# Reordering of the per-step work on all four compute engines in the software-pipelined layer loop

A Trainium2 kernel in raw Bass, reviewed for correctness before it was run.

## The reference

~~~python
import numpy as np
import jax
import jax.numpy as jnp
def _softmax(x, axis=-1):
    return jax.nn.softmax(x, axis=axis)
def _gelu(x):
    return jax.nn.gelu(x, approximate=True)
def _silu(x):
    return jax.nn.silu(x)
def _sigmoid(x):
    return jax.nn.sigmoid(x)
def _layernorm(x, axis=-1, eps=1e-05):
    m = jnp.mean(x, axis=axis, keepdims=True)
    v = jnp.var(x, axis=axis, keepdims=True)
    return (x - m) / jnp.sqrt(v + eps)
def _scatter_add(tgt, idx, src, axis=0):
    return tgt.at[idx].add(src)
def _segment_sum(src, seg, n):
    return jax.ops.segment_sum(src, seg, n)
kernel_name = 'mk_sandwich_d1_jaxref_r8_123417'
def setup_inputs(seed: int=0):
    np.random.seed(seed)
    _w = jnp.asarray
    def _L0_attn_setup():
        import jax, jax.numpy as jnp
        import numpy as np
        EPS = 1e-08
        def rms_norm_multihead(x, weight):
            x32 = x.astype(jnp.float32)
            normed = x32 * jax.lax.rsqrt(jnp.mean(x32 * x32, axis=-1, keepdims=True) + EPS)
            return normed.astype(x.dtype) * weight
        key = jax.random.key(seed)
        k0, k1, k2 = jax.random.split(key, 3)
        B, L, D, H = (2, 128, 128, 16)
        d = D // H
        X = jax.random.normal(k0, (B, L, D), dtype=jnp.float32)
        Wq = jax.random.normal(k1, (D, D), dtype=jnp.float32) * 0.02
        Wv = jax.random.normal(k2, (D, D), dtype=jnp.float32) * 0.02
        q_norm_w = jnp.ones((H, d), dtype=jnp.float32)
        v_norm_w = jnp.ones((H, d), dtype=jnp.float32)
        return {'X': X, 'Wq': Wq, 'Wv': Wv, 'q_norm_w': q_norm_w, 'v_norm_w': v_norm_w}
    _L0_attn_in = _L0_attn_setup()
    def _L0_ffn_setup():
        import jax, jax.numpy as jnp
        import numpy as np
        DIM = 128
        DEPTH = 6
        HEADS = 16
        DIM_HEAD = 64
        WINDOW = 32
        INNER = HEADS * DIM_HEAD
        DIM_INNER = int(DIM * 4 * 2 / 3)
        QK_SCALE = 8.0
        def shift_tokens(t):
            a, s = jnp.split(t, 2, -1)
            s = jnp.pad(s, ((0, 0), (1, 0), (0, 0)))[:, :-1]
            return jnp.concatenate([a, s], -1)
        def l2norm(t):
            return t / jnp.maximum(jnp.linalg.norm(t, axis=-1, keepdims=True), 1e-12)
        def rotate_half(x):
            x1, x2 = jnp.split(x, 2, -1)
            return jnp.concatenate([-x2, x1], -1)
        def rotary_tables(n):
            half = jnp.arange(0, DIM_HEAD, 2, dtype=jnp.float32)
            inv_freq = 1.0 / 10000.0 ** (half / DIM_HEAD)
            t = jnp.arange(n, dtype=jnp.float32)
            freqs = t[:, None] * inv_freq[None, :]
            freqs = jnp.concatenate([freqs, freqs], -1)
            base_scale = (half + 0.4 * DIM_HEAD) / (1.4 * DIM_HEAD)
            power = (t - n // 2) / (WINDOW // 2)
            scale = base_scale[None, :] ** power[:, None]
            scale = jnp.concatenate([scale, scale], -1)
            return (freqs, scale)
        def local_attention(q, k, v):
            b, h, n, d = q.shape
            w = WINDOW
            nw = n // w
            bq = q.reshape(b, h, nw, w, d)
            bk = k.reshape(b, h, nw, w, d)
            bv = v.reshape(b, h, nw, w, d)
            def look(t):
                p = jnp.pad(t, ((0, 0), (0, 0), (1, 0), (0, 0), (0, 0)))
                return jnp.concatenate([p[:, :, :nw], p[:, :, 1:]], axis=3)
            bk2, bv2 = (look(bk), look(bv))
            seq = jnp.arange(n).reshape(nw, w)
            seq_p = jnp.pad(seq, ((1, 0), (0, 0)), constant_values=-1)
            jt = jnp.concatenate([seq_p[:nw], seq_p[1:]], axis=1)
            it = seq[:, :, None]
            jb = jt[:, None, :]
            mask = (it < jb) | (it > jb + w) | (jb == -1)
            sim = jnp.einsum('bhwie,bhwje->bhwij', bq, bk2) * QK_SCALE
            sim = jnp.where(mask, -jnp.finfo(sim.dtype).max, sim)
            attn = jax.nn.softmax(sim, -1)
            out = jnp.einsum('bhwij,bhwje->bhwie', attn, bv2)
            return out.reshape(b, h, n, d)
        def attn_layer(x, Wqkv, qs, ksc, Wo):
            b, n, _ = x.shape
            qkv = x @ Wqkv
            q, k, v = jnp.split(qkv, 3, -1)
            sh = lambda t: t.reshape(b, n, HEADS, DIM_HEAD).transpose(0, 2, 1, 3)
            q, k, v = (sh(q), sh(k), sh(v))
            q = l2norm(q) * qs
            k = l2norm(k) * ksc
            freqs, scale = rotary_tables(n)
            cos, sin = (jnp.cos(freqs), jnp.sin(freqs))
            q = q * cos * scale + rotate_half(q) * sin * scale
            inv = 1.0 / scale
            k = k * cos * inv + rotate_half(k) * sin * inv
            out = local_attention(q, k, v)
            out = out.transpose(0, 2, 1, 3).reshape(b, n, INNER)
            return out @ Wo
        def ffn_layer(x, g, bln, W1, b1, W2, b2):
            mu = x.mean(-1, keepdims=True)
            var = ((x - mu) ** 2).mean(-1, keepdims=True)
            xn = (x - mu) / jnp.sqrt(var + 1e-05) * g + bln
            hg = xn @ W1 + b1
            a, gate = jnp.split(hg, 2, -1)
            return a * jax.nn.gelu(gate, approximate=False) @ W2 + b2
        key = jax.random.key(seed)
        ks = jax.random.split(key, 8)
        B, N = (2, 256)
        init = lambda k, shape: jax.random.normal(k, shape, jnp.float32) * 0.02
        return {'x': jax.random.normal(ks[0], (B, N, DIM), jnp.float32), 'Wqkv': init(ks[1], (DEPTH, DIM, 3 * INNER)), 'q_scale': jnp.ones((DEPTH, DIM_HEAD), jnp.float32), 'k_scale': jnp.ones((DEPTH, DIM_HEAD), jnp.float32), 'Wo': init(ks[2], (DEPTH, INNER, DIM)), 'ln_g': jnp.ones((DEPTH, DIM), jnp.float32), 'ln_b': jnp.zeros((DEPTH, DIM), jnp.float32), 'W1': init(ks[3], (DEPTH, DIM, 2 * DIM_INNER)), 'b1': jnp.zeros((DEPTH, 2 * DIM_INNER), jnp.float32), 'W2': init(ks[4], (DEPTH, DIM_INNER, DIM)), 'b2': jnp.zeros((DEPTH, DIM), jnp.float32)}
    _L0_ffn_in = _L0_ffn_setup()
    _d = {'L0_attn_X': _L0_attn_in['X'], 'L0_attn_Wq': _L0_attn_in['Wq'], 'L0_attn_Wv': _L0_attn_in['Wv'], 'L0_attn_q_norm_w': _L0_attn_in['q_norm_w'], 'L0_attn_v_norm_w': _L0_attn_in['v_norm_w'], 'L0_ffn_Wqkv': _L0_ffn_in['Wqkv'], 'L0_ffn_q_scale': _L0_ffn_in['q_scale'], 'L0_ffn_k_scale': _L0_ffn_in['k_scale'], 'L0_ffn_Wo': _L0_ffn_in['Wo'], 'L0_ffn_ln_g': _L0_ffn_in['ln_g'], 'L0_ffn_ln_b': _L0_ffn_in['ln_b'], 'L0_ffn_W1': _L0_ffn_in['W1'], 'L0_ffn_b1': _L0_ffn_in['b1'], 'L0_ffn_W2': _L0_ffn_in['W2'], 'L0_ffn_b2': _L0_ffn_in['b2']}
    _x0 = _d['L0_attn_X']
    _d['L0_attn_X'] = jax.random.normal(jax.random.fold_in(jax.random.key(seed), 1), (2, 1024, 128), dtype=_x0.dtype)
    del _x0
    return _d
def reference(L0_attn_X, L0_attn_Wq, L0_attn_Wv, L0_attn_q_norm_w, L0_attn_v_norm_w, L0_ffn_Wqkv, L0_ffn_q_scale, L0_ffn_k_scale, L0_ffn_Wo, L0_ffn_ln_g, L0_ffn_ln_b, L0_ffn_W1, L0_ffn_b1, L0_ffn_W2, L0_ffn_b2):
    def _L0_attn_ref(X, Wq, Wv, q_norm_w, v_norm_w):
        import jax, jax.numpy as jnp
        import numpy as np
        EPS = 1e-08
        def rms_norm_multihead(x, weight):
            x32 = x.astype(jnp.float32)
            normed = x32 * jax.lax.rsqrt(jnp.mean(x32 * x32, axis=-1, keepdims=True) + EPS)
            return normed.astype(x.dtype) * weight
        B, L, D = X.shape
        H, d = q_norm_w.shape
        K = X.reshape(B, L, H, d)
        Q = rms_norm_multihead((X @ Wq.T).reshape(B, L, H, d), q_norm_w)
        V = rms_norm_multihead((X @ Wv.T).reshape(B, L, H, d), v_norm_w)
        W = jnp.cumsum(jnp.einsum('blhd,blhe->blhde', K, V), axis=1)
        out = jnp.einsum('blhd,blhde->blhe', Q, W).reshape(B, L, D)
        return out
    def _L0_ffn_ref(x, Wqkv, q_scale, k_scale, Wo, ln_g, ln_b, W1, b1, W2, b2):
        import jax, jax.numpy as jnp
        import numpy as np
        DIM = 128
        DEPTH = 6
        HEADS = 16
        DIM_HEAD = 64
        WINDOW = 32
        INNER = HEADS * DIM_HEAD
        DIM_INNER = int(DIM * 4 * 2 / 3)
        QK_SCALE = 8.0
        def shift_tokens(t):
            a, s = jnp.split(t, 2, -1)
            s = jnp.pad(s, ((0, 0), (1, 0), (0, 0)))[:, :-1]
            return jnp.concatenate([a, s], -1)
        def l2norm(t):
            return t / jnp.maximum(jnp.linalg.norm(t, axis=-1, keepdims=True), 1e-12)
        def rotate_half(x):
            x1, x2 = jnp.split(x, 2, -1)
            return jnp.concatenate([-x2, x1], -1)
        def rotary_tables(n):
            half = jnp.arange(0, DIM_HEAD, 2, dtype=jnp.float32)
            inv_freq = 1.0 / 10000.0 ** (half / DIM_HEAD)
            t = jnp.arange(n, dtype=jnp.float32)
            freqs = t[:, None] * inv_freq[None, :]
            freqs = jnp.concatenate([freqs, freqs], -1)
            base_scale = (half + 0.4 * DIM_HEAD) / (1.4 * DIM_HEAD)
            power = (t - n // 2) / (WINDOW // 2)
            scale = base_scale[None, :] ** power[:, None]
            scale = jnp.concatenate([scale, scale], -1)
            return (freqs, scale)
        def local_attention(q, k, v):
            b, h, n, d = q.shape
            w = WINDOW
            nw = n // w
            bq = q.reshape(b, h, nw, w, d)
            bk = k.reshape(b, h, nw, w, d)
            bv = v.reshape(b, h, nw, w, d)
            def look(t):
                p = jnp.pad(t, ((0, 0), (0, 0), (1, 0), (0, 0), (0, 0)))
                return jnp.concatenate([p[:, :, :nw], p[:, :, 1:]], axis=3)
            bk2, bv2 = (look(bk), look(bv))
            seq = jnp.arange(n).reshape(nw, w)
            seq_p = jnp.pad(seq, ((1, 0), (0, 0)), constant_values=-1)
            jt = jnp.concatenate([seq_p[:nw], seq_p[1:]], axis=1)
            it = seq[:, :, None]
            jb = jt[:, None, :]
            mask = (it < jb) | (it > jb + w) | (jb == -1)
            sim = jnp.einsum('bhwie,bhwje->bhwij', bq, bk2) * QK_SCALE
            sim = jnp.where(mask, -jnp.finfo(sim.dtype).max, sim)
            attn = jax.nn.softmax(sim, -1)
            out = jnp.einsum('bhwij,bhwje->bhwie', attn, bv2)
            return out.reshape(b, h, n, d)
        def attn_layer(x, Wqkv, qs, ksc, Wo):
            b, n, _ = x.shape
            qkv = x @ Wqkv
            q, k, v = jnp.split(qkv, 3, -1)
            sh = lambda t: t.reshape(b, n, HEADS, DIM_HEAD).transpose(0, 2, 1, 3)
            q, k, v = (sh(q), sh(k), sh(v))
            q = l2norm(q) * qs
            k = l2norm(k) * ksc
            freqs, scale = rotary_tables(n)
            cos, sin = (jnp.cos(freqs), jnp.sin(freqs))
            q = q * cos * scale + rotate_half(q) * sin * scale
            inv = 1.0 / scale
            k = k * cos * inv + rotate_half(k) * sin * inv
            out = local_attention(q, k, v)
            out = out.transpose(0, 2, 1, 3).reshape(b, n, INNER)
            return out @ Wo
        def ffn_layer(x, g, bln, W1, b1, W2, b2):
            mu = x.mean(-1, keepdims=True)
            var = ((x - mu) ** 2).mean(-1, keepdims=True)
            xn = (x - mu) / jnp.sqrt(var + 1e-05) * g + bln
            hg = xn @ W1 + b1
            a, gate = jnp.split(hg, 2, -1)
            return a * jax.nn.gelu(gate, approximate=False) @ W2 + b2
        for i in range(DEPTH):
            x = attn_layer(shift_tokens(x), Wqkv[i], q_scale[i], k_scale[i], Wo[i]) + x
            x = ffn_layer(shift_tokens(x), ln_g[i], ln_b[i], W1[i], b1[i], W2[i], b2[i]) + x
        return x
    x = L0_attn_X
    x = x + _layernorm(_L0_attn_ref(_layernorm(x, axis=-1), L0_attn_Wq, L0_attn_Wv, L0_attn_q_norm_w, L0_attn_v_norm_w), axis=-1)
    x = x + _layernorm(_L0_ffn_ref(_layernorm(x, axis=-1), L0_ffn_Wqkv, L0_ffn_q_scale, L0_ffn_k_scale, L0_ffn_Wo, L0_ffn_ln_g, L0_ffn_ln_b, L0_ffn_W1, L0_ffn_b1, L0_ffn_W2, L0_ffn_b2), axis=-1)
    return x
_drawn_inputs = setup_inputs
def setup_inputs(seed=0):
    import zlib
    import numpy as np
    out = dict(_drawn_inputs(seed))
    spreads = {'L0_attn_q_norm_w': (1.0, 0.2),
     'L0_attn_v_norm_w': (1.0, 0.2),
     'L0_ffn_q_scale': (1.0, 0.6),
     'L0_ffn_k_scale': (1.0, 0.6),
     'L0_ffn_ln_g': (1.0, 0.6),
     'L0_ffn_ln_b': (0.0, 0.8),
     'L0_ffn_b1': (0.0, 0.8),
     'L0_ffn_b2': (0.0, 0.346)}
    factors = {'L0_ffn_W1': 4.488, 'L0_ffn_W2': 4.424}
    for name, (base, spread) in spreads.items():
        noise = np.random.default_rng([zlib.crc32(name.encode()), seed]).standard_normal(out[name].shape)
        drawn = base * np.exp(spread * noise) if base else spread * noise
        out[name] = jnp.asarray(drawn.astype(out[name].dtype))
    for name, factor in factors.items():
        out[name] = (out[name] * factor).astype(out[name].dtype)
    return out
~~~

## The kernel before

This version passed the check below.

Parts that the change does not touch are left out, as marked.

~~~python
from contextlib import ExitStack
import concourse.bass as bass
from concourse import mybir
ALU = mybir.AluOpType
ACT = mybir.ActivationFunctionType
AX = mybir.AxisListType
F32 = mybir.dt.float32
I32 = mybir.dt.int32
P = 128
LAYERS = 6
BATCH, SEQ = 2, 1024
BPB = SEQ // P
NB = BATCH * BPB
STEPS = LAYERS * NB
HEADS, DH = 16, 64
INNER = HEADS * DH
FT = INNER // P
WIN = 32
NW = P // WIN
FF = 341
FFT = [(0, 128), (128, 128), (256, FF - 256)]
LH, LD = 16, 8
SPREADS = 16 * 2 * (NW + 1)
MASKED = -4e37
SCORE_SCALE = 8.0
ROOTS = 2 * HEADS + 1
NEWTON = 3
ROOT_OPS = 3 + 3 * NEWTON
GUESS = float(0x5f3759df - 2 ** 22 - 2 ** 30)
# ... lines 30 to 34 left out
def build(nc, x_in, wqv_in, lin_w_in, wqkv_in, scales_in, wo_in, w1_in, b1_in, w2_in, cols_in,
          square_in, head_in, window_in, rope_in, out):
    with ExitStack() as ctx:
        def sb(name, shape, stack=ctx):
            return stack.enter_context(nc.sbuf_tensor(name, shape, F32))
        def sem(name, stack=ctx):
            return stack.enter_context(nc.semaphore(name))
        x1 = sb("x1", [P, NB, P])
        xT = sb("xT", [P, NB * P])
        square = sb("square", [P, 4, P])
        eps = sb("eps", [P, 2])
        ident, mean_w, causal, head_blocks = (square[:, k, :] for k in range(4))
        linear_attention(nc, ctx, x_in, wqv_in, lin_w_in, square_in, head_in, x1, xT, square, eps)
        layers(nc, ctx, wqkv_in, scales_in, wo_in, w1_in, b1_in, w2_in, cols_in, window_in, rope_in,
               xT, ident, mean_w, eps)
        last_norm(nc, ctx, x1, xT, ident, eps, out)
class Norm:
    def __init__(self, nc, ctx, tag, eps):
        self.eps = eps
        def sb(name, shape):
            return ctx.enter_context(nc.sbuf_tensor(f"{tag}_{name}", shape, F32))
        def sem(name):
            return ctx.enter_context(nc.semaphore(f"{tag}_{name}"))
# ... lines 58 to 74 left out
    def scalar(self, act, k, dst):
        act.wait_ge(self.centered, k)
        act.activation(self.sq[:, :, :], dst, ACT.Square).then_inc(self.squared, 1)
        act.wait_ge(self.varsum, k)
        act.activation(self.std[:, :], self.var[:, :], ACT.Sqrt, scale=1.0 / P, bias=self.eps)\
           .then_inc(self.rooted, 1)
def linear_attention(nc, outer, x_in, wqv_in, lin_w_in, square_in, head_in, x1, xT, square, eps):
    ident, _, causal, head_blocks = (square[:, k, :] for k in range(4))
    HALF = NB // 2
    NH2 = 2 * LH
    with ExitStack() as ctx:
        def sb(name, shape):
            return ctx.enter_context(nc.sbuf_tensor(name, shape, F32))
        def sem(name):
            return ctx.enter_context(nc.semaphore(name))
# ... lines 90 to 109 left out
        ps = ctx.enter_context(nc.psum_tensor("ps_lin", [P, 4096], F32))
# ... lines 111 to 123 left out
        x1_summed, xT_done, eps_set = sem("x1_summed"), sem("xT_done"), sem("eps_set")
        norm = Norm(nc, ctx, "ln", eps[:, 0:1])
        block = ctx.enter_context(nc.Block())
        @block.sync
        def _(sp):
            sp.dma_start(x[:, :, :], x_in.rearrange("(n p) d -> p n d", p=P)).then_inc(x_loaded, 16)
            sp.dma_start(square[:, :, :], square_in).then_inc(c_loaded, 16)
            sp.dma_start(head_of[:, :], head_in).then_inc(c_loaded, 16)
            sp.dma_start(wqv[:, :], wqv_in).then_inc(w_loaded, 16)
            sp.dma_start(lin_w[:, :], lin_w_in.partition_broadcast(P)).then_inc(w_loaded, 16)
        @block.tensor
        def _(pe):
# ... lines 136 to 172 left out
            def pair(i, last=False):
                for u in range(2):
                    pe.wait_ge(causal_cut, i + u + 1)
                    if last and u:
                        pe.wait_ge(out_copied, NB - 1)
                    else:
# ... lines 179 to 188 left out
        def _(act):
# ... lines 190 to 193 left out
            for g, src in enumerate((psb, psa)):
# ... lines 195 to 197 left out
                act.wait_ge(qv_summed, g + 1)
                act.activation(qvstd[:, :], qvss[:, :], ACT.Sqrt, scale=1.0 / LD, bias=eps[:, 1:2])\
                   .then_inc(qv_rooted, 1)
            act.wait_ge(qsT_done, 1)
# ... lines 202 to 211 left out
            def pair(i, last=False):
                for u in range(2):
                    n = i + u
                    act.wait_ge(out_done, n + 1)
                    act.activation(o[:, bass.ds(n, 1), :].rearrange("p a d -> p (a d)"), ps_out, ACT.Copy)\
                       .then_inc(out_copied, 1)
                    if not last:
                        act.wait_ge(state_done, n + 1)
                        stage(n + 2, u)
# ... lines 221 to 228 left out
        def _(dve):
# ... lines 230 to 248 left out
            def step(n, u, last=False):
                if not last:
                    cut_heads(n + 1, 1 - u)
                dve.wait_ge(scored, n + 1)
# ... lines 253 to 257 left out
            for b in range(BATCH):
                base = b * BPB
                dve.memset(state[:, :], 0.0).then_inc(state_kept, 1)
                def pair(i, last_of_row=False, last=False):
                    for u in range(2):
                        n = i + u
                        step(n, u, last=last and u == 1)
                        if not (last_of_row and u == 1):
                            dve.wait_ge(state_kept, n + 1)
                            dve.tensor_tensor(state[:, :], state[:, :], delta[:, :], ALU.add)\
# ... lines 268 to 278 left out
        def _(pool):
            pool.memset(eps[:, 0:1], 1e-5).then_inc(eps_set, 1)
            pool.memset(eps[:, 1:2], 1e-8).then_inc(eps_set, 1)
            pool.wait_ge(w_loaded, 32)
            for g in range(2):
# ... lines 284 to 286 left out
def layers(nc, outer, wqkv_in, scales_in, wo_in, w1_in, b1_in, w2_in, cols_in, window_in, rope_in,
           xT, ident, mean_w, eps):
    with ExitStack() as ctx:
        def sb(name, shape):
            return ctx.enter_context(nc.sbuf_tensor(name, shape, F32))
        def sem(name):
            return ctx.enter_context(nc.semaphore(name))
        def psum(name):
            return ctx.enter_context(nc.psum_tensor(name, [P, 1024], F32))
# ... lines 296 to 311 left out
        root = sb("root", [P, ROOTS])
        warm = sb("warm", [P, 1])
        rot = sb("rot", [P, 2, 2, HEADS, 2, DH // 2])
        rot_sin = sb("rot_sin", [P, 2, HEADS, 2, DH // 2])
# ... lines 316 to 336 left out
        names = (
            "tables_loaded wqkv_loaded wo_loaded w1_loaded w2_loaded v_spread "
            "q_proj k_proj v_proj qT_done kT_done scores_done pT_done vwin_free attnT_done wo_done "
            "mean_done var_done rstd_spread up_done down_done "
            "staged1 carried1 qT_copied kT_copied q_squared k_squared v_copied exped pT_copied attnT_copied "
            "xc_squared gelued warmed "
            "cleared tabled q_turned k_turned q_summed k_summed refined "
            "masked maxed summed inverted normed residual1 shifted2 carried2 centered hatted "
            "xn2_ready gated x_ready "
            "cleared_pool max_taken q_folded k_folded q_added q_scaled k_added k_scaled"
        ).split()
        S = {name: sem(name) for name in names}
        block = ctx.enter_context(nc.Block())
        AHEAD, BEHIND = 2, 3
        def runs(n):
            return not isinstance(n, int) or 0 <= n < STEPS
        def slots(u):
            return (r0, r1, r2) if u == 0 else (r0, r2, r1)
# ... lines 355 to 365 left out
        def _(sp):
# ... lines 367 to 385 left out
            def spread_v(n, u):
                turn = n + 1 if isinstance(n, int) else sp.snap(n + 1)
                sp.wait_ge(S["v_copied"], turn)
                sp.wait_ge(S["vwin_free"], turn)
# ... lines 390 to 426 left out
        def _(pe):
# ... lines 428 to 439 left out
            def score(n, u, dst):
                pe.wait_ge(S["qT_copied"], n + 1)
                pe.wait_ge(S["kT_copied"], n + 1)
                for f in range(FT):
                    for w in range(NW):
# ... lines 445 to 447 left out
                last.then_inc(S["scores_done"], 1)
            def attend(n, dst):
                pe.wait_ge(S["pT_copied"], n + 1)
                pe.wait_ge(S["v_spread"], SPREADS * (n + 1))
# ... lines 452 to 457 left out
            def out_project(n):
# ... lines 459 to 463 left out
                last.then_inc(S["wo_done"], 1)
            def ff_mean(n):
                pe.wait_ge(S["residual1"], n + 1)
                pe.matmul(pm[:, 512:512 + P], mean_w, xs2[:, 0:P], start=True, stop=True).then_inc(S["mean_done"], 1)
            def ff_var(n):
                pe.wait_ge(S["xc_squared"], n + 1)
                if runs(n - 2):
                    pe.wait_ge(S["x_ready"], NB + n - 1)
                pe.matmul(pm[:, 0:P], xcsq[:, :], mean_w, start=True, stop=True)\
                  .then_inc(S["var_done"], 1)
            def spread_rstd(n):
                pe.wait_ge(S["refined"], ROOT_OPS * (n + 4))
                pe.matmul(pm[:, 0:P], root[:, 2 * HEADS:ROOTS].broadcast_to([P, P]), ident,
                          start=True, stop=True).then_inc(S["rstd_spread"], 1)
            def ff_up(n, dst):
                pe.wait_ge(S["xn2_ready"], n + 1)
                pe.wait_ge(S["w1_loaded"], 16 * (n // NB + 1))
                for half in range(2):
                    for t, (at, rows) in enumerate(FFT):
                        last = pe.matmul(dst[0:rows, 512 * half + t * P:512 * half + (t + 1) * P],
                                         w1[:, half * FF + at:half * FF + at + rows], xn2[:, :],
                                         start=True, stop=True)
                last.then_inc(S["up_done"], 1)
            def ff_down(n):
                pe.wait_ge(S["gated"], 3 * (n + 1))
                if runs(n + 1):
                    pe.wait_ge(S["hatted"], n + 2)
                pe.wait_ge(S["w2_loaded"], 48 * (n // NB + 1))
                for t, (at, rows) in enumerate(FFT):
                    last = pe.matmul(pm[:, 0:P], w2[0:rows, t, :], hid[0:rows, t, :], start=(t == 0),
                                     stop=(t == 2))
                last.then_inc(S["down_done"], 1)
            def step(n, u):
                a, b, c = slots(u)
                if runs(n):
                    if isinstance(n, int) and n == 0:
                        pe.wait_ge(S["k_turned"], 3 * 2)
                    score(n, u, c)
                if runs(n - 3):
                    if not runs(n):
                        pe.wait_ge(S["gated"], 3 * (n - 3))
                    ff_up(n - 3, a)
                if runs(n - 1):
                    out_project(n - 1)
                if runs(n + 2):
                    project(n + 2, u, 1, b, "k_proj")
                    if isinstance(n, int) and n == -1:
                        pe.wait_ge(S["q_turned"], 3)
                    if runs(n - 3):
                        pe.wait_ge(S["gated"], 3 * (n - 2))
                    project(n + 2, u, 0, a, "q_proj")
                if runs(n + 1):
                    if runs(n):
                        pe.wait_ge(S["masked"], n + 1)
                    else:
                        pe.wait_ge(S["k_turned"], 3)
                    project(n + 1, 1 - u, 2, c, "v_proj")
                if runs(n - 2):
                    spread_rstd(n - 2)
                if runs(n):
                    pe.wait_ge(S["exped"], n + 1)
                    if runs(n + 2):
                        pe.wait_ge(S["k_turned"], 3 * (n + 3))
                    transpose_all(b, probs[:, :, :].rearrange("p h k -> p (h k)"), "pT_done")
                if runs(n + 1):
                    pe.wait_ge(S["q_scaled"], n + 2)
                    pe.wait_ge(S["v_copied"], n + 2)
                    transpose_all(c, rot[:, 1 - u, 0, :, :, :].rearrange("p h a d -> p (h a d)"), "qT_done")
                if runs(n):
                    attend(n, b)
                if runs(n + 1):
                    if runs(n + 2):
                        pe.wait_ge(S["q_turned"], 3 * (n + 3))
                    elif runs(n - 3):
                        pe.wait_ge(S["gated"], 3 * (n - 2))
                    pe.wait_ge(S["k_scaled"], n + 2)
                    transpose_all(a, rot[:, 1 - u, 1, :, :, :].rearrange("p h a d -> p (h a d)"), "kT_done")
                if runs(n - 1):
                    ff_mean(n - 1)
                if runs(n - 3):
                    ff_down(n - 3)
                if runs(n):
                    pe.wait_ge(S["normed"], n + 1)
                    if runs(n + 1):
                        pe.wait_ge(S["qT_copied"], n + 2)
                    transpose_all(c, attn[:, :, :].rearrange("p h d -> p (h d)"), "attnT_done")
                if runs(n - 1):
                    ff_var(n - 1)
            run(pe, step)
        @block.scalar
        def _(act):
            def stage(n, u):
                act.wait_ge(S["x_ready"], n + 1)
                if not (isinstance(n, int) and n == 0):
                    act.wait_ge(S["carried1"], n)
                x = slot(n)
                act.activation(xs1[0:64, u, 0:P], x[0:64, :], ACT.Copy)
                act.activation(xs1[64:P, u, 1:P + 1], x[64:P, :], ACT.Copy)
                act.activation(xs1[64:P, u, 0:1], carry1[64:P, bass.ds(n % BPB, 1)], ACT.Copy)\
                   .then_inc(S["staged1"], 1)
                act.activation(carry1[64:P, bass.ds(n % BPB + 1, 1)],
                               xT[64:P, bass.ds((n % NB) * P + P - 1, 1)], ACT.Copy).then_inc(S["carried1"], 1)
            def copy_k(n, u, src):
                act.wait_ge(S["kT_done"], n + 1)
                src = src[:, :].rearrange("p (f t) -> p f t", f=FT)
                for s in range(2):
                    rows = slice(64 * s, 64 * s + 64)
                    act.activation(kT[rows, 1 - u, :, s, 0:WIN], src[rows, :, P - WIN:P], ACT.Copy)
                    last = act.activation(kT[rows, u, :, s, WIN:WIN + P], src[rows, :, :], ACT.Copy)
                last.then_inc(S["kT_copied"], 1)
            def square(n, k, src, proj, summed, done):
                act.wait_ge(S[proj], n + 1)
                if not (isinstance(n, int) and n == 0):
                    act.wait_ge(S[summed], n)
                act.activation(squares[:, k, :], src[:, :], ACT.Square).then_inc(S[done], 1)
            def copy_v(n, u, src):
                act.wait_ge(S["v_proj"], n + 1)
                if not (isinstance(n, int) and n == 0):
                    act.wait_ge(S["v_spread"], SPREADS * n)
                act.activation(vtok[:, u, :, :, :].rearrange("p s f d -> p f s d"),
                               src[:, :].rearrange("p (f s d) -> p f s d", f=FT, s=2), ACT.Copy)\
                   .then_inc(S["v_copied"], 1)
            def exp(n):
                act.wait_ge(S["max_taken"], n + 1)
                act.activation(probs[:, :, :], sm[:, :, :], ACT.Exp, scale=SCORE_SCALE)\
                   .then_inc(S["exped"], 1)
            def copy_out(src, dst, waits, done, n):
                act.wait_ge(S[waits], n + 1)
                act.activation(dst[:, :, :].rearrange("p f t -> p (f t)"), src[:, :], ACT.Copy)\
                   .then_inc(S[done], 1)
            def ff_square(n):
                act.wait_ge(S["centered"], n + 1)
                act.activation(xcsq[:, :], xc[:, :], ACT.Square).then_inc(S["xc_squared"], 1)
            def ff_gelu(n, src):
                act.wait_ge(S["up_done"], n + 1)
                for t, (at, rows) in enumerate(FFT):
                    last = act.activation(gate[0:rows, t, :], src[0:rows, 512 + t * P:512 + (t + 1) * P],
                                          ACT.Gelu, bias=b1[0:rows, t, bass.ds(2 * (n // NB) + 1, 1)])
                last.then_inc(S["gelued"], 1)
            def step(n, u):
                a, b, c = slots(u)
                if runs(n - 3):
                    if not (isinstance(n, int) and n == 3):
                        act.wait_ge(S["warmed"], n - 3)
                    act.activation(warm[:, :], eps[:, 0:1], ACT.Gelu).then_inc(S["warmed"], 1)
                    ff_gelu(n - 3, a)
                if runs(n):
                    exp(n)
                if runs(n + 2):
                    square(n + 2, 1, b, "k_proj", "k_summed", "k_squared")
                    square(n + 2, 0, a, "q_proj", "q_summed", "q_squared")
                if runs(n + 1):
                    copy_v(n + 1, 1 - u, c)
                if runs(n):
                    copy_out(b, pT, "pT_done", "pT_copied", n)
                if runs(n + 1):
                    copy_out(c, qT, "qT_done", "qT_copied", n + 1)
                    copy_k(n + 1, 1 - u, a)
                if runs(n - 1):
                    ff_square(n - 1)
                if runs(n + 3):
                    stage(n + 3, 1 - u)
                if runs(n):
                    copy_out(c, attnT, "attnT_done", "attnT_copied", n)
            act.wait_ge(S["tables_loaded"], 7 * 16)
            act.wait_ge(S["cleared_pool"], 3)
            act.wait_ge(S["cleared"], 1)
            stage(0, 0)
            run(act, step)
        @block.vector
        def _(dve):
            def tables(entry, layer, parity):
                dve.tensor_tensor(table[:, bass.ds(parity * BPB + entry, 1), :, :]
                                  .rearrange("p a k d -> p (a k d)"),
                                  rope[:, bass.ds(entry, 1), :, :].rearrange("p a k d -> p (a k d)"),
                                  scales[:, bass.ds(layer, 1), :, :].rearrange("p a k d -> p (a k d)"),
                                  ALU.mult).then_inc(S["tabled"], 1)
            def turn(n, u, k, src, squared, turned, added):
                dve.wait_ge(S[squared], n + 1)
                if not (isinstance(n, int) and n == 0):
                    dve.wait_ge(S[added], n)
                entry = ((n // NB) % 2) * BPB + n % BPB
                cos = table[:, bass.ds(entry, 1), 2 * k, :].rearrange("p a d -> p (a d)")
                v = src[:, :].rearrange("p (h a d) -> p h a d", h=HEADS, a=2)
                dve.tensor_tensor(rot[:, u, k, :, :, :].rearrange("p h a d -> p h (a d)"),
                                  src[:, :].rearrange("p (h d) -> p h d", h=HEADS),
                                  bcast(cos, 1, HEADS), ALU.mult).then_inc(S[turned], 1)
                for a in range(2):
                    sin = table[:, bass.ds(entry, 1), 2 * k + 1, 32 * a:32 * a + 32]\
                        .rearrange("p a d -> p (a d)")
                    dve.tensor_tensor(rot_sin[:, k, :, a, :], v[:, :, 1 - a, :], bcast(sin, 1, HEADS),
                                      ALU.mult).then_inc(S[turned], 1)
            def norm_square(n, k, folded, summed):
                dve.wait_ge(S[folded], n + 1)
                dve.tensor_reduce(ss[:, k, :], squares[:, k, :].rearrange("p (h a d) -> p h a d", h=HEADS, a=2)
                                  [:, :, 0, :], AX.X, ALU.add).then_inc(S[summed], 1)
            def find_roots(n):
                before = ROOT_OPS * (n + 1)
                if runs(n + 1):
                    dve.wait_ge(S["q_summed"], n + 2)
                    dve.wait_ge(S["k_summed"], n + 2)
                    dve.tensor_scalar(minus_half[:, 0:2 * HEADS], ss[:, :, :].rearrange("p k h -> p (k h)"),
                                      1e-24, -0.5, ALU.max, ALU.mult)\
                       .then_inc(S["refined"], 1 if runs(n - 2) else 2)
                if runs(n - 2):
                    dve.wait_ge(S["var_done"], n - 1)
                    dve.tensor_scalar(minus_half[:, 2 * HEADS:ROOTS], pm[:, 0:1], 1e-5, -0.5, ALU.add, ALU.mult)\
                       .then_inc(S["refined"], 1 if runs(n + 1) else 2)
                dve.wait_ge(S["refined"], before + 2)
                if runs(n):
                    dve.wait_ge(S["k_scaled"], n + 1)
                if runs(n - 3):
                    dve.wait_ge(S["rstd_spread"], n - 2)
                dve.tensor_scalar(root[:, :].bitcast(I32), minus_half[:, :].bitcast(I32), -0.5, GUESS,
                                  ALU.mult, ALU.add).then_inc(S["refined"], 1)
                for i in range(NEWTON):
                    dve.wait_ge(S["refined"], before + 3 + 3 * i)
                    dve.tensor_tensor(root_t[:, :], minus_half[:, :], root[:, :], ALU.mult)\
                       .then_inc(S["refined"], 1)
                    dve.wait_ge(S["refined"], before + 4 + 3 * i)
                    dve.tensor_tensor(root_t[:, :], root_t[:, :], root[:, :], ALU.mult)\
                       .then_inc(S["refined"], 1)
                    dve.wait_ge(S["refined"], before + 5 + 3 * i)
                    dve.scalar_tensor_tensor(out=root[:, :], in0=root_t[:, :], scalar=1.5, in1=root[:, :],
                                             op0=ALU.add, op1=ALU.mult).then_inc(S["refined"], 1)
            def mask(n, u, src):
                dve.wait_ge(S["scores_done"], n + 1)
                m = window[:, bass.ds((n // 2) % 4, 1), :].rearrange("p a k -> p (a k)") if u == 0 \
                    else window[:, 1, :]
                dve.tensor_tensor(sm[:, :, :], src[:, :].rearrange("p (h k) -> p h k", h=HEADS),
                                  bcast(m, 1, HEADS), ALU.add).then_inc(S["masked"], 1)
                dve.wait_ge(S["masked"], n + 1)
                dve.tensor_reduce(rowmax[:, :], sm[:, :, :], AX.X, ALU.max).then_inc(S["maxed"], 1)
            def sums(n):
                dve.wait_ge(S["exped"], n + 1)
                dve.tensor_reduce(rowsum[:, :], probs[:, :, :], AX.X, ALU.add).then_inc(S["summed"], 1)
                dve.wait_ge(S["summed"], n + 1)
                dve.reciprocal(rinv[:, :], rowsum[:, :]).then_inc(S["inverted"], 1)
            def normalise(n, src):
                dve.wait_ge(S["vwin_free"], n + 2)
                dve.wait_ge(S["inverted"], n + 1)
                dve.tensor_tensor(attn[:, :, :], src[:, :].rearrange("p (h d) -> p h d", h=HEADS),
                                  bcast(rinv[:, :], 2, DH), ALU.mult).then_inc(S["normed"], 1)
            def residual1(n):
# ... lines 708 to 710 left out
                dve.tensor_tensor(xs2[64:P, 1:P + 1], y[64:P, :], x[64:P, :], ALU.add).then_inc(S["shifted2"], 1)
                if not (isinstance(n, int) and n == 0):
                    dve.wait_ge(S["carried2"], n)
                dve.tensor_copy(xs2[64:P, 0:1], carry2[64:P, bass.ds(n % BPB, 1)])
                dve.wait_ge(S["shifted2"], n + 1)
                dve.tensor_tensor(x, y, x, ALU.add).then_inc(S["residual1"], 1)
                dve.tensor_copy(carry2[64:P, bass.ds(n % BPB + 1, 1)], xs2[64:P, P:P + 1])\
                   .then_inc(S["carried2"], 1)
            def center(n):
                dve.wait_ge(S["mean_done"], n + 1)
                dve.tensor_tensor(xc[:, :], xs2[:, 0:P], pm[:, 512:512 + P], ALU.subtract)\
                   .then_inc(S["centered"], 1)
            def ff_norm(n):
                dve.wait_ge(S["rstd_spread"], n + 1)
                dve.tensor_tensor(xhat[:, :], xc[:, :], pm[:, 0:P], ALU.mult).then_inc(S["hatted"], 1)
                dve.wait_ge(S["hatted"], n + 1)
                layer = n // NB
                dve.tensor_scalar(xn2[:, :], xhat[:, :], cols[:, 0, bass.ds(layer, 1)],
                                  cols[:, 1, bass.ds(layer, 1)], ALU.mult, ALU.add)\
                   .then_inc(S["xn2_ready"], 1)
            def ff_gate(n, src):
                dve.wait_ge(S["gelued"], n + 1)
                for t, (at, rows) in enumerate(FFT):
                    dve.scalar_tensor_tensor(out=hid[0:rows, t, :], in0=src[0:rows, t * P:(t + 1) * P],
                                             scalar=b1[0:rows, t, bass.ds(2 * (n // NB), 1)],
                                             in1=gate[0:rows, t, :], op0=ALU.add, op1=ALU.mult)\
                       .then_inc(S["gated"], 1)
            def residual2(n):
                dve.wait_ge(S["down_done"], n + 1)
                dve.wait_ge(S["residual1"], n + 1)
                dve.scalar_tensor_tensor(out=slot(n), in0=pm[:, 0:P], scalar=cols[:, 2, bass.ds(n // NB, 1)],
                                         in1=slot(n), op0=ALU.add, op1=ALU.add).then_inc(S["x_ready"], 1)
            def step(n, u):
                a, b, c = slots(u)
                if runs(n):
                    mask(n, u, c)
                if runs(n - 3):
                    ff_gate(n - 3, a)
                if runs(n + 1) or runs(n - 2):
                    find_roots(n)
                if u == 0 and runs(n) and not (isinstance(n, int) and n >= STEPS - 2):
                    tables((n // 2) % BPB, (n // NB + 1) % LAYERS, (n // NB + 1) % 2)
                if runs(n - 1):
                    residual1(n - 1)
                if runs(n + 2):
                    if u == 0:
                        dve.wait_ge(S["tabled"], BPB + n // 2 + 1)
                    turn(n + 2, u, 1, b, "k_squared", "k_turned", "k_added")
                    turn(n + 2, u, 0, a, "q_squared", "q_turned", "q_added")
                if runs(n - 2):
                    ff_norm(n - 2)
                if runs(n):
                    sums(n)
                if runs(n + 2):
                    norm_square(n + 2, 1, "k_folded", "k_summed")
                if runs(n):
                    normalise(n, b)
                if runs(n - 1):
                    center(n - 1)
                if runs(n - 3):
                    residual2(n - 3)
                if runs(n + 2):
                    norm_square(n + 2, 0, "q_folded", "q_summed")
            dve.memset(minus_half[:, :], -0.5)
            dve.memset(carry1[:, :], 0.0).then_inc(S["cleared"], 1)
            dve.memset(carry2[:, :], 0.0).then_inc(S["x_ready"], NB)
            dve.wait_ge(S["tables_loaded"], 7 * 16)
            for entry in range(BPB):
                tables(entry, 0, 0)
            dve.wait_ge(S["tabled"], BPB)
            run(dve, step)
        @block.gpsimd
        def _(pool):
            pool.memset(kT[:, :, :, :, :], 0.0).then_inc(S["cleared_pool"], 1)
            pool.memset(vwin[:, :, :, :, :], 0.0).then_inc(S["vwin_free"], 1)
            pool.memset(vtok[:, :, :, :, :], 0.0).then_inc(S["cleared_pool"], 1)
            pool.memset(xs1[:, :, :], 0.0).then_inc(S["cleared_pool"], 1)
            def add(n, u, k, turned, added):
                pool.wait_ge(S[turned], 3 * (n + 1))
                r = rot[:, u, k, :, :, :].rearrange("p h a d -> p h (a d)")
                pool.tensor_tensor(r, r, rot_sin[:, k, :, :, :].rearrange("p h a d -> p h (a d)"), ALU.add)\
                    .then_inc(S[added], 1)
            def fold(n, k, squared, folded):
                pool.wait_ge(S[squared], n + 1)
                halves = squares[:, k, :].rearrange("p (h a d) -> p h a d", h=HEADS, a=2)
                pool.tensor_tensor(halves[:, :, 0, :], halves[:, :, 0, :], halves[:, :, 1, :], ALU.add)\
                    .then_inc(S[folded], 1)
            def scale(n, u, k, added, scaled):
                pool.wait_ge(S[added], n + 1)
                pool.wait_ge(S["refined"], ROOT_OPS * (n + 1))
                r = rot[:, u, k, :, :, :].rearrange("p h a d -> p h (a d)")
                pool.tensor_tensor(r, r, bcast(root[:, k * HEADS:(k + 1) * HEADS], 2, DH), ALU.mult).then_inc(S[scaled], 1)
            def take_max(n):
                pool.wait_ge(S["maxed"], n + 1)
                pool.tensor_tensor(sm[:, :, :], sm[:, :, :], bcast(rowmax[:, :], 2, 2 * WIN), ALU.subtract)\
                    .then_inc(S["max_taken"], 1)
            def step(n, u):
                if runs(n):
                    take_max(n)
                if runs(n + 1):
                    scale(n + 1, 1 - u, 0, "q_added", "q_scaled")
                    scale(n + 1, 1 - u, 1, "k_added", "k_scaled")
                if runs(n + 2):
                    fold(n + 2, 1, "k_squared", "k_folded")
                    fold(n + 2, 0, "q_squared", "q_folded")
                    add(n + 2, u, 1, "k_turned", "k_added")
                    add(n + 2, u, 0, "q_turned", "q_added")
            run(pool, step)
def last_norm(nc, outer, x1, xT, ident, eps, out):
    with ExitStack() as ctx:
        y = ctx.enter_context(nc.sbuf_tensor("y", [P, NB, P], F32))
        ps = ctx.enter_context(nc.psum_tensor("ps_last", [P, NB * P], F32))
        turned = ctx.enter_context(nc.semaphore("turned"))
        added = ctx.enter_context(nc.semaphore("added"))
        stored = ctx.enter_context(nc.semaphore("stored"))
        norm = Norm(nc, ctx, "ln_last", eps[:, 0:1])
        block = ctx.enter_context(nc.Block())
        @block.tensor
        def _(pe):
            for n in range(NB):
                last = pe.transpose(ps[:, n * P:(n + 1) * P], xT[:, n * P:(n + 1) * P], ident)
            last.then_inc(turned, 1)
        @block.scalar
        def _(act):
            norm.scalar(act, 1, y[:, :, :])
        @block.vector
        def _(dve):
            dve.wait_ge(turned, 1)
            norm.vector(dve, 1, ps[:, :].rearrange("p (n d) -> p n d", n=NB), y[:, :, :])
            dve.wait_ge(norm.done, 1)
            dve.tensor_tensor(y[:, :, :], y[:, :, :], x1[:, :, :], ALU.add).then_inc(added, 1)
        @block.sync
        def _(sp):
            sp.wait_ge(added, 1)
            sp.dma_start(out.rearrange("(n p) d -> p n d", p=P), y[:, :, :]).then_inc(stored, 16)
            sp.wait_ge(stored, 16)
def _constants(np):
# ... lines 848 to 850 left out
    blocks = (i[:, None] // LD == i[None, :] // LD).astype(float)
    square = np.stack([eye, np.full((P, P), 1.0 / P), causal, blocks], 1).astype(np.float32)
    head = (i[:, None] // LD == np.arange(LH)[None, :]).astype(np.float32)
    q = (i % WIN)[:, None]
# ... lines 855 to 863 left out
    power = (t - SEQ // 2) / np.float32(WIN // 2)
    scale = base[None, :] ** power[:, None]
    cos, sin = np.cos(freqs), np.sin(freqs)
    both = lambda a, b: np.concatenate([a, b], -1)
    parts = [both(cos * scale, cos * scale), both(-sin * scale, sin * scale),
             both(cos / scale, cos / scale), both(-sin / scale, sin / scale)]
    rope = np.stack(parts, 1).reshape(BPB, P, 4, DH).transpose(1, 0, 2, 3).astype(np.float32)
    return square, head, window, np.ascontiguousarray(rope)
def kernel(L0_attn_X, L0_attn_Wq, L0_attn_Wv, L0_attn_q_norm_w, L0_attn_v_norm_w, L0_ffn_Wqkv,
           L0_ffn_q_scale, L0_ffn_k_scale, L0_ffn_Wo, L0_ffn_ln_g, L0_ffn_ln_b, L0_ffn_W1, L0_ffn_b1,
# ... lines 874 to 877 left out
    a = np.asarray
    square, head, window, rope = _constants(np)
    qs, ks = a(L0_ffn_q_scale), a(L0_ffn_k_scale)
    laid = {
# ... lines 882 to 890 left out
        "cols": np.stack([a(L0_ffn_ln_g).T, a(L0_ffn_ln_b).T, a(L0_ffn_b2).T], 1),
        "square": square, "head": head, "window": window, "rope": rope,
    }
    laid = {f"in_{name}": np.ascontiguousarray(v) for name, v in laid.items()}
    nc = bacc.Bacc("TRN2", target_bir_lowering=False, num_devices=1)
    args = [nc.dram_tensor(name, v.shape, mybir.dt.from_np(v.dtype), kind="ExternalInput").ap()
            for name, v in laid.items()]
    out = nc.dram_tensor("out_x", (BATCH * SEQ, P), F32, kind="ExternalOutput").ap()
# ... lines 899 to 902 left out
~~~

## The change

The change shortens the critical path of each pipeline step by moving work to where its inputs are ready. The feed-forward up-projection and its GELU run one step earlier (`n - 2` instead of `n - 3`), after the key transpose has been copied out of the shared PSUM slot. The mean matmul and the centring move forward so that squaring and variance start sooner. Key scaling on GpSimd goes ahead of the max subtraction, and the root search goes ahead of masking.

~~~diff
--- before.py
+++ after.py
@@ -498,12 +498,8 @@
                 if runs(n):
                     if isinstance(n, int) and n == 0:
                         pe.wait_ge(S["k_turned"], 3 * 2)
                     score(n, u, c)
-                if runs(n - 3):
-                    if not runs(n):
-                        pe.wait_ge(S["gated"], 3 * (n - 3))
-                    ff_up(n - 3, a)
                 if runs(n - 1):
                     out_project(n - 1)
                 if runs(n + 2):
                     project(n + 2, u, 1, b, "k_proj")
@@ -519,8 +515,10 @@
                         pe.wait_ge(S["k_turned"], 3)
                     project(n + 1, 1 - u, 2, c, "v_proj")
                 if runs(n - 2):
                     spread_rstd(n - 2)
+                if runs(n - 1):
+                    ff_mean(n - 1)
                 if runs(n):
                     pe.wait_ge(S["exped"], n + 1)
                     if runs(n + 2):
                         pe.wait_ge(S["k_turned"], 3 * (n + 3))
@@ -528,21 +526,25 @@
                 if runs(n + 1):
                     pe.wait_ge(S["q_scaled"], n + 2)
                     pe.wait_ge(S["v_copied"], n + 2)
                     transpose_all(c, rot[:, 1 - u, 0, :, :, :].rearrange("p h a d -> p (h a d)"), "qT_done")
-                if runs(n):
-                    attend(n, b)
                 if runs(n + 1):
                     if runs(n + 2):
                         pe.wait_ge(S["q_turned"], 3 * (n + 3))
                     elif runs(n - 3):
                         pe.wait_ge(S["gated"], 3 * (n - 2))
                     pe.wait_ge(S["k_scaled"], n + 2)
                     transpose_all(a, rot[:, 1 - u, 1, :, :, :].rearrange("p h a d -> p (h a d)"), "kT_done")
-                if runs(n - 1):
-                    ff_mean(n - 1)
+                if runs(n):
+                    attend(n, b)
                 if runs(n - 3):
                     ff_down(n - 3)
+                if runs(n - 2):
+                    if runs(n + 1):
+                        pe.wait_ge(S["kT_copied"], n + 2)
+                    elif runs(n - 3):
+                        pe.wait_ge(S["gated"], 3 * (n - 2))
+                    ff_up(n - 2, a)
                 if runs(n):
                     pe.wait_ge(S["normed"], n + 1)
                     if runs(n + 1):
                         pe.wait_ge(S["qT_copied"], n + 2)
@@ -601,29 +603,31 @@
                                           ACT.Gelu, bias=b1[0:rows, t, bass.ds(2 * (n // NB) + 1, 1)])
                 last.then_inc(S["gelued"], 1)
             def step(n, u):
                 a, b, c = slots(u)
-                if runs(n - 3):
-                    if not (isinstance(n, int) and n == 3):
-                        act.wait_ge(S["warmed"], n - 3)
-                    act.activation(warm[:, :], eps[:, 0:1], ACT.Gelu).then_inc(S["warmed"], 1)
-                    ff_gelu(n - 3, a)
+                if runs(n + 2):
+                    square(n + 2, 1, b, "k_proj", "k_summed", "k_squared")
                 if runs(n):
                     exp(n)
                 if runs(n + 2):
-                    square(n + 2, 1, b, "k_proj", "k_summed", "k_squared")
                     square(n + 2, 0, a, "q_proj", "q_summed", "q_squared")
                 if runs(n + 1):
                     copy_v(n + 1, 1 - u, c)
                 if runs(n):
                     copy_out(b, pT, "pT_done", "pT_copied", n)
                 if runs(n + 1):
                     copy_out(c, qT, "qT_done", "qT_copied", n + 1)
-                    copy_k(n + 1, 1 - u, a)
                 if runs(n - 1):
                     ff_square(n - 1)
+                if runs(n + 1):
+                    copy_k(n + 1, 1 - u, a)
                 if runs(n + 3):
                     stage(n + 3, 1 - u)
+                if runs(n - 2):
+                    if not (isinstance(n, int) and n == 2):
+                        act.wait_ge(S["warmed"], n - 2)
+                    act.activation(warm[:, :], eps[:, 0:1], ACT.Gelu).then_inc(S["warmed"], 1)
+                    ff_gelu(n - 2, a)
                 if runs(n):
                     copy_out(c, attnT, "attnT_done", "attnT_copied", n)
             act.wait_ge(S["tables_loaded"], 7 * 16)
             act.wait_ge(S["cleared_pool"], 3)
@@ -670,9 +674,9 @@
                     dve.tensor_scalar(minus_half[:, 2 * HEADS:ROOTS], pm[:, 0:1], 1e-5, -0.5, ALU.add, ALU.mult)\
                        .then_inc(S["refined"], 1 if runs(n + 1) else 2)
                 dve.wait_ge(S["refined"], before + 2)
                 if runs(n):
-                    dve.wait_ge(S["k_scaled"], n + 1)
+                    dve.wait_ge(S["q_scaled"], n + 1)
                 if runs(n - 3):
                     dve.wait_ge(S["rstd_spread"], n - 2)
                 dve.tensor_scalar(root[:, :].bitcast(I32), minus_half[:, :].bitcast(I32), -0.5, GUESS,
                                   ALU.mult, ALU.add).then_inc(S["refined"], 1)
@@ -741,14 +745,14 @@
                 dve.scalar_tensor_tensor(out=slot(n), in0=pm[:, 0:P], scalar=cols[:, 2, bass.ds(n // NB, 1)],
                                          in1=slot(n), op0=ALU.add, op1=ALU.add).then_inc(S["x_ready"], 1)
             def step(n, u):
                 a, b, c = slots(u)
-                if runs(n):
-                    mask(n, u, c)
                 if runs(n - 3):
                     ff_gate(n - 3, a)
                 if runs(n + 1) or runs(n - 2):
                     find_roots(n)
+                if runs(n):
+                    mask(n, u, c)
                 if u == 0 and runs(n) and not (isinstance(n, int) and n >= STEPS - 2):
                     tables((n // 2) % BPB, (n // NB + 1) % LAYERS, (n // NB + 1) % 2)
                 if runs(n - 1):
                     residual1(n - 1)
@@ -756,18 +760,18 @@
                     if u == 0:
                         dve.wait_ge(S["tabled"], BPB + n // 2 + 1)
                     turn(n + 2, u, 1, b, "k_squared", "k_turned", "k_added")
                     turn(n + 2, u, 0, a, "q_squared", "q_turned", "q_added")
+                if runs(n - 1):
+                    center(n - 1)
                 if runs(n - 2):
                     ff_norm(n - 2)
                 if runs(n):
                     sums(n)
                 if runs(n + 2):
                     norm_square(n + 2, 1, "k_folded", "k_summed")
                 if runs(n):
                     normalise(n, b)
-                if runs(n - 1):
-                    center(n - 1)
                 if runs(n - 3):
                     residual2(n - 3)
                 if runs(n + 2):
                     norm_square(n + 2, 0, "q_folded", "q_summed")
@@ -804,13 +808,14 @@
                 pool.wait_ge(S["maxed"], n + 1)
                 pool.tensor_tensor(sm[:, :, :], sm[:, :, :], bcast(rowmax[:, :], 2, 2 * WIN), ALU.subtract)\
                     .then_inc(S["max_taken"], 1)
             def step(n, u):
+                if runs(n + 1):
+                    scale(n + 1, 1 - u, 1, "k_added", "k_scaled")
                 if runs(n):
                     take_max(n)
                 if runs(n + 1):
                     scale(n + 1, 1 - u, 0, "q_added", "q_scaled")
-                    scale(n + 1, 1 - u, 1, "k_added", "k_scaled")
                 if runs(n + 2):
                     fold(n + 2, 1, "k_squared", "k_folded")
                     fold(n + 2, 0, "q_squared", "q_folded")
                     add(n + 2, u, 1, "k_turned", "k_added")
~~~

## The check

The check is the build for the chip, then a run in the instruction-level simulator with its race detector on. The run must end, and the outputs must be finite and agree with the reference within bounds. The ways it can end:

A. it passes
B. a data race: two accesses to the same memory (SBUF, PSUM or DRAM) that nothing orders, a PSUM bank conflict among them
C. a semaphore race: a wait that different increments can meet, or an increment or clear that is not ordered with a wait and can change what the wait sees
D. deadlock or hang: instructions wait on each other for ever, whether the build finds the cycle, the simulator stops, or the run times out
E. NaN or inf turns up in an output or on the way
F. wrong values: finite, but they differ from the reference by more than the check allows
G. a read of memory that was never written or still holds another tile's data, or an access out of bounds
H. the build refuses the kernel: no space, an operand or instruction that the hardware rules do not allow, or a check of the builder such as low-precision accumulation
I. the chip stops the program with an error

## The review, before the run

**Slot `a` (r0), the buffer whose schedule changes most.** In step n its order is `q_proj(n+2)`, kT(n+1), `ff_up(n-2)`.
- `project(n + 2, u, 0, a, "q_proj")` waits for `gated` at 3(n-2). That is `ff_gate(n-3)`, which itself waits for `gelued`, so both readers of the previous `ff_up` are done.
- The kT transpose waits for `q_turned` at 3(n+3).
- `ff_up(n-2)` waits for `kT_copied` at n+2, or for `gated` at 3(n-2) in the tail. At n = STEPS-1, STEPS and STEPS+1 that covers the preceding `ff_up`. Safe.

**`gate`, `hid`, `xn2`.** `ff_gelu(n-2)` waits for `up_done`. The PE reaches that matmul only after `ff_down(n-3)` has waited for `gated` 3(n-2), so `gate` is free. `ff_gate(n-3)` follows `ff_up(n-3)`, which comes after `ff_down(n-4)` on the PE, so `hid` is free. `xn2` is free because `ff_gate(n-3)` in the same DVE step implies `up_done` n-2. Safe.

**`pm`.** Bank 0 runs rstd, `hatted`, down, `x_ready`, var, `refined`, and every hand-over has a wait. Bank 1 holds the mean after `residual1`. The next output projection follows `ff_var`, whose `xc_squared` wait implies that `center` has read the mean. The body of `out_project` is hidden, but its place relative to `ff_var` is unchanged.

**`root`.** GpSimd now scales k first and q last, and `find_roots` waits for `q_scaled` n+1, the later of the two. Safe.

**Deadlock.**
- `mask` after `find_roots` matches GpSimd's new order: scale k, then `take_max`.
- `center(n-1)` needs `mean_done` n. `ff_mean` now sits early in the PE step, and its `residual1` is earlier on DVE.
- `ff_up(n-2)` needs `xn2_ready` n-1 from the same step, and nothing ahead of `ff_norm` on DVE waits for `ff_up(n-2)`.
- ACT copies k before it waits for `up_done`. No cycle found. The w1 reload code is hidden, but the first layer change comes late.

**`warmed`.** The first use is at n = 2 with no wait. Step 3 waits for 1, so the counts match.

**`xc`, the place of least trust.** `center` writes `xc[:, :]` and `ff_norm` reads `xc[:, :]`. Every use is unindexed, so there is one copy.

The old DVE step ran `ff_norm(n-2)` first and `center(n-1)` near its end, so `ff_norm` saw tile n-2. The new step runs `center(n - 1)` immediately before `ff_norm(n - 2)`. At n = 2, `center(1)` overwrites the centred tile 0 and `ff_norm(0)` then reads `xc`.

What orders that read after the write? `ff_norm(0)` waits only for `rstd_spread` at 1. That signal comes from `spread_rstd(0)`, which depends on `refined` from `find_roots(2)`. It sits on the PE before the `ff_mean(1)` that feeds `center(1)`, so it says nothing about `center(1)` having finished. `ff_norm` has no wait for `centered`.

The old order was covered through `centered`, `xc_squared`, `var_done`, `refined` and `rstd_spread`, but for the same tile. That chain covers `center(0)`, not `center(1)`.

This is a read-after-write between consecutive DVE instructions with no semaphore. The Trainium skill ("VectorE: DVE Perf Modes") states that the pipeline drain does not make such a pair safe.

On DVE, ACT and GpSimd the kernel guards same-engine pairs everywhere else. `ff_norm` waits for its own `hatted`, `sums` waits for `summed`, and ACT waits for `warmed` only to rewrite a scratch column that nobody reads. That points to a detector that checks same-engine order.

Even if the pair were ordered, the data would be wrong. Tile n-2 would be normalised as `xc` of tile n-1 times the rstd of tile n-2, on every step except the last tile's. The output would miss by far, so passing is not plausible. The only doubt is whether the race report or the comparison comes first. The race arises at step 2, long before any output.

**Numerics.** The wrong product stays finite, so no NaN is expected.

Chances: A 2%, B 75%, C 1%, D 3%, E 1%, F 16%, G 1%, H 1%, I 0%.

Forecast: B

## The result

The version failed with a data race.

~~~text
RaceCondition: Single-core race (core 0)
READ(xc) without proper synchronization with prior op WRITE(xc) which is DVE instruction #209, but this READ is only synchronized with DVE instructions through #201.
Prior Instruction I-3041 : DVE TensorTensor wait:S[mean_done]>=2 out=[dt.float32@xc_set:[[128, 128], [1, 128]]] in=[dt.float32@xs2_set:[[129, 128], [1, 128]], dt.float32@pm_set+512:[[1024, 128], [1, 128]]] op=AluOpType.subtract  update:S[centered]++1
Current Instruction I-3043 : DVE TensorTensor wait:S[rstd_spread]>=1 out=[dt.float32@xhat_set:[[128, 128], [1, 128]]] in=[dt.float32@xc_set:[[128, 128], [1, 128]], dt.float32@pm_set:[[1024, 128], [1, 128]]] op=AluOpType.mult  update:S[hatted]++1
~~~

## The repair

A later version passed the same check. Against the failing version:

~~~diff
--- before.py
+++ after.py
@@ -755,22 +755,22 @@
                 if u == 0 and runs(n) and not (isinstance(n, int) and n >= STEPS - 2):
                     tables((n // 2) % BPB, (n // NB + 1) % LAYERS, (n // NB + 1) % 2)
                 if runs(n - 1):
                     residual1(n - 1)
                 if runs(n + 2):
                     if u == 0:
                         dve.wait_ge(S["tabled"], BPB + n // 2 + 1)
                     turn(n + 2, u, 1, b, "k_squared", "k_turned", "k_added")
                     turn(n + 2, u, 0, a, "q_squared", "q_turned", "q_added")
+                if runs(n - 2):
+                    ff_norm(n - 2)
                 if runs(n - 1):
                     center(n - 1)
-                if runs(n - 2):
-                    ff_norm(n - 2)
                 if runs(n):
                     sums(n)
                 if runs(n + 2):
                     norm_square(n + 2, 1, "k_folded", "k_summed")
                 if runs(n):
                     normalise(n, b)
                 if runs(n - 3):
                     residual2(n - 3)
                 if runs(n + 2):
~~~

## Why

**The fault.** `xc` is one buffer with no tile index. `center` writes it (`dve.tensor_tensor(xc[:, :], xs2[:, 0:P], ...)`) and `ff_norm` reads it (`dve.tensor_tensor(xhat[:, :], xc[:, :], pm[:, 0:P], ALU.mult)`). The change put `center(n - 1)` directly in front of `ff_norm(n - 2)` in the DVE step.

**The trip.** The writer in the message waits for `mean_done` of 2. `center` waits for n+1, so it is `center(1)`. The reader waits for `rstd_spread` of 1, so it is `ff_norm(0)`. Both run in step n = 2, the first step in which `ff_norm` runs.

**Why nothing orders the pair.** `ff_norm(0)` waits only for `rstd_spread`.
- `spread_rstd(0)` waits for `refined` at `ROOT_OPS * (n + 4)` = 12 · 4 = 48. That is the end of `find_roots(2)`, where `before` = 36 and the twelve increments bring it to 48. `find_roots(2)` stands ahead of `center(1)` on DVE.
- `center(1)` increments `centered`, and no printed DVE instruction waits for that semaphore.

**The number #201.** Counting back from #209 in the DVE step, and counting compute instructions only, the two `turn` calls are six (#203 to #208) and the `carry2` copy is #202. The `tensor_tensor` that increments `residual1` is then #201. It is what DVE knows to be complete: `center(1)` waited for `mean_done`, and `ff_mean(1)` had waited for `residual1` of 2. The count fits exactly, but the numbering rule is inferred.

**It is also the wrong tile.** Even with the pair ordered, `xc` would hold tile n-1 while `pm` holds the rstd of tile n-2. STEPS is 6 · 16 = 96, and both calls run for n = 2 to 96. Only at n = 97, where `center` does not run, would `ff_norm` find its own tile. The run stopped at the race, so the wrong values themselves are not run.

**The repair.** Its only edit swaps the two calls, so `ff_norm(n - 2)` comes first. This is a cure.
- *Read after write:* `ff_norm(0)` now reads what `center(0)` wrote in step 1. That write goes through `centered`, `ff_square`, `xc_squared`, `ff_var` and `var_done`, and `find_roots(2)` waits for `var_done` on DVE itself.
- *Write after read:* `center(1)` now overwrites `xc` after `ff_norm(0)`. `ff_norm` contains `dve.wait_ge(S["hatted"], n + 1)` between its two instructions, so its read of `xc` is complete before `center` is reached. The ScalarE read in `ff_square(0)` is covered by the same `var_done` wait.

A wait for `centered` at `n + 2` in `ff_norm` would order the reported pair but keep the wrong tile, and for the last tile that count is never reached (not run).

**Not involved.** The earlier `ff_mean` and `ff_up`, the moved GELU, the `find_roots`/`mask` swap, the `q_scaled` wait and GpSimd's new order all stay in the version that passed. `center` also stays ahead of `sums`, so moving it forward was sound as far as just behind `ff_norm`.

## On a chip

It would do harm on a chip: `ff_norm`'s read would see the next tile's centred values wherever `center`'s write had landed, and no timing of the two instructions as issued makes the result dependable. The wrong tile rests on the code. The Trainium skill ("VectorE: DVE Perf Modes") adds that the drain between two DVE instructions does not protect a read after a write, so part of the operand could also be stale.

## The review in hindsight

The review forecast B and named the two instructions that the tool reported, with the right trip: "At n = 2, `center(1)` overwrites the centred tile 0 and `ff_norm(0)` then reads `xc`."

Two steps decided it. The first was noting that `xc` is unindexed and asking which tile it holds at each read, before and after the reorder. The second was following `ff_norm`'s only wait back through `rstd_spread` and `refined` to `find_roots(2)`, which precedes `center(1)`, so that wait could not cover the new write.

It also separated the missing order from the wrong tile, and used the step at which each would show to choose between B and F. No real flaw is visible in the part that settled the result. Its clearances of the slot `a`, `pm`, `root`, `gate` and `hid` changes agree with the repaired version, which keeps those changes and passes.

## What to carry to other kernels

When calls are reordered inside one step of a software pipeline, list each single-copy buffer they share and write down which tile it holds at each read; a producer for tile n-1 must not move ahead of the consumer for tile n-2. Follow the consumer's wait back to the exact producer instance it covers, because a chain that proves the previous tile's write does not by itself prove the new one. On VectorE, adjacency in program order does not count as ordering. When a race is reported, check that the ordered version would read the right data before adding a wait.
